# A change to a kernel

A Trainium2 kernel in Tile for eight cores. Each change is traced through the code before it is run; then its result is given, and at the end why.

## The inputs

From the reference program:

~~~python
kernel_name = 'mk_xattn_seq_d1_seqx_r2_03d48e'
~~~

The reference program's inputs, by name, type and shape, before any split over the cores:

~~~text
x: bfloat16 [4, 1024, 1024]
ctx_2048: bfloat16 [4, 1601, 1024]
mask_Bx1xSxS2_ff0: bfloat16 [4, 1, 1024, 1601]
L0_xattn_Wq: bfloat16 [1024, 1024]
L0_xattn_bq: bfloat16 [1024]
L0_xattn_Wk: bfloat16 [1024, 256]
L0_xattn_bk: bfloat16 [256]
L0_xattn_Wv: bfloat16 [1024, 256]
L0_xattn_bv: bfloat16 [256]
L0_xattn_Wo: bfloat16 [1024, 1024]
L0_xattn_bo: bfloat16 [1024]
L0_xattn_gamma: bfloat16 [1024]
L0_xattn_beta: bfloat16 [1024]
~~~

## The kernel

This version passes the check below.

~~~python
from contextlib import ExitStack
from concourse import bass, mybir
from concourse.libnrt import PhysicalAddress, logical_to_physical_core_id
from concourse.kernels.custom_comms.mesh import tile_mesh_allgather_device
from concourse.masks import make_identity
from concourse.replica_groups import get_dma_mask_from_physical
F32 = mybir.dt.float32
BF16 = mybir.dt.bfloat16
AF = mybir.ActivationFunctionType
ALU = mybir.AluOpType
P = 128
S = 1601
NS = 13
H = 1024
LB = 4
EPS = 1e-6
NARMS = 128
PB = 22
PB2 = 17
SCALE = 32 ** -0.5
RZ_LO, RZ_HI = 1e-30, 1e20
MASK_OFF, MASK_LO, MASK_HI = -300.0, -60.0, 20.0
def input_shard_spec():
    return {
        "x": (("core_a", "core_b"), "hbm", None),
        "ctx_2048": (("core_a", "core_b"), None, None),
        "mask_Bx1xSxS2_ff0": (("core_a", "core_b"), None, "hbm", None),
    }
def rows(s):
    return min(P, S - s * P)
def kernel(tc, ins, outs):
    nc = tc.nc
    x = ins["x"][0]
    ctx = ins["ctx_2048"][0]
    mask = ins["mask_Bx1xSxS2_ff0"][0, 0]
    wq, wk, wv, wo = (ins["L0_xattn_W" + c] for c in "qkvo")
    bq, bk, bv, bo = (ins["L0_xattn_b" + c] for c in "qkvo")
    gamma, beta = ins["L0_xattn_gamma"], ins["L0_xattn_beta"]
    out = outs[0]
    outer = ExitStack()
    es = ExitStack()
    with outer:
        const = outer.enter_context(tc.sbuf_pool(name="const", bufs=1))
        late = outer.enter_context(ExitStack())
        ec = es.enter_context
        outer.push(es)
        two = ec(tc.sbuf_pool(name="two", bufs=2))
        four = ec(tc.sbuf_pool(name="four", bufs=4))
        pp = ec(tc.sbuf_pool(name="pp", bufs=PB))
        ps_s = ec(tc.psum_pool(name="ps_s", bufs=3))
        ps_m = ec(tc.psum_pool(name="ps_m", bufs=1))
        x_sb = const.tile([P, LB, H], BF16, name="x_sb")
        wqp = const.tile([P, 2, 8, 4, P], BF16, name="wqp")
        wk_sb = const.tile([P, 8, 256], BF16, name="wk_sb")
        wv_sb = const.tile([P, 8, 256], BF16, name="wv_sb")
        brow = const.tile([10, P], BF16, name="brow")
        bvb = const.tile([P, 256], BF16, name="bvb")
        ctxT = const.tile([P, 8, NS * P], BF16, name="ctxT")
        KT = const.tile([P, 2, NS * P], BF16, name="KT")
        V = const.tile([P, NS + 1, 8, 34], BF16, name="V")
        vlast = const.tile([16, 2, 16, 34], BF16, name="vlast")
        klast = const.tile([P, 2, 64], BF16, name="klast")
        kpat = const.tile([P, 68], BF16, name="kpat")
        biasc = const.tile([P, 10], F32, name="biasc")
        mhalf = const.tile([P, 1], F32, name="mhalf")
        epst = const.tile([P, 1], F32, name="epst")
        rzall = const.tile([P, LB, 32], F32, name="rzall")
        mok = const.tile([P, 2, LB, 2], F32, name="mok")
        mcnt = const.tile([P, 3, LB, 2], F32, name="mcnt")
        ones = const.tile([P, 1], BF16, name="ones")
        okm = const.tile([P, 2 * LB * 32 + 4 * LB], F32, name="okm")
        flags = const.tile([1, 8, 16], F32, name="flags")
        ident = const.tile([P, P], BF16, name="ident")
        blocks = [(i * P, P) for i in range(LB)]
        NB = len(blocks)
        recv = [nc.dram_tensor(f"recv{i}", [8, n, H], BF16) for i, (_, n) in enumerate(blocks)]
        cc = ec(tc.collective(replica_groups=[list(range(8))], shared_outs=[r[:] for r in recv] + [flags[:]], sems=NB + 7))
        ec(tc.manual_schedule())
        early = ExitStack()
        outer.push(early)
        pp2 = early.enter_context(tc.sbuf_pool(name="pp2", bufs=PB2, side="right"))
        ps2 = ExitStack()
        outer.push(ps2)
        ps_x = [ps2.enter_context(tc.psum_pool(name="ps_x", bufs=1))]
        x_r = x.rearrange("(b p) h -> p b h", p=P)
        wq_r = wq[:, :].rearrange("(k p) n -> p k n", p=P)
        wk_r = wk[:, :].rearrange("(k p) n -> p k n", p=P)
        wv_r = wv[:, :].rearrange("(k p) n -> p k n", p=P)
        wo_r = wo[:, :].rearrange("(k p) n -> p k n", p=P)
        ld = nc.sync.dma_start
        ctx_nat = {}
        mask_nat = {}
        wq_st = {}
        def load_ctx(s):
            t = pp2.tile([P, H], BF16, name="q")
            ctx_nat[s] = t
            n = rows(s)
            ld(out=t[:n, :], in_=ctx[s * P : s * P + n, :])
        def load_mask(lb):
            t = two.tile([P, S], BF16, name="maskn")
            mask_nat[lb] = t
            ld(out=t[:], in_=mask[lb * P : (lb + 1) * P, :])
        def load_x(lb):
            ld(out=x_sb[:, lb, :], in_=x_r[:, lb, :])
        def load_wq(c, i):
            t = pp2.tile([P, H], BF16, name="q")
            wq_st[c, i] = t
            ld(out=t[:].rearrange("p (k n) -> p k n", k=2), in_=wq_r[:, 2 * i : 2 * i + 2, c * 512 : c * 512 + 512])
        def perm_wq(c, k, op):
            op(wqp[:, c, k].rearrange("p g (j d) -> p g j d", j=4), wq_st[c, k // 2][:, (k % 2) * 512 : (k % 2) * 512 + 512].rearrange("p (j g d) -> p g j d", j=4, g=4))
        ld(out=brow[0:4, :].rearrange("g (j d) -> g j d", j=4), in_=bq[0:512].rearrange("(j g d) -> g j d", j=4, g=4))
        ld(out=brow[4:8, :].rearrange("g (j d) -> g j d", j=4), in_=bq[512:1024].rearrange("(j g d) -> g j d", j=4, g=4))
        ld(out=brow[8:10, :], in_=bk[:].rearrange("(c n) -> c n", c=2))
        load_ctx(0)
        ld(out=wk_sb[:], in_=wk_r)
        load_x(0)
        for i in range(4):
            load_wq(0, i)
        load_ctx(1)
        load_mask(0)
        load_ctx(2)
        load_ctx(3)
        load_ctx(4)
        ld(out=bvb[:], in_=bv[None, :].to_broadcast([P, 256]))
        ld(out=wv_sb[:], in_=wv_r)
        for s in range(5, 9):
            load_ctx(s)
        load_x(1)
        for i in range(4):
            load_wq(1, i)
        warm = const.tile([P, 512], BF16, name="warm")[:]
        nc.vector.memset(warm, 0.0)
        make_identity(nc, ident[:])
        nc.vector.memset(V[:, :, :, 32:33], 1.0)
        nc.vector.memset(mhalf[:], -0.5)
        nc.vector.memset(ones[:], 1.0)
        nc.vector.memset(epst[:], EPS)
        nc.gpsimd.memset(kpat[:], 0.0)
        for j in range(4):
            nc.gpsimd.memset(kpat[32 * j : 32 * j + 32, :].rearrange("p (g w) -> p g w", w=17)[:, :, 4 * j : 4 * j + 1], 1.0)
        for c in range(2):
            nc.gpsimd.tensor_copy(vlast[:, c, :, 32:33], ident[:16, :16, None])
        xT = {}
        QT = {}
        emT = {}
        onat = {}
        flip = [0]
        now = [-1]
        def misc(shape, dt):
            flip[0] ^= 1
            pool = ps_x[0] if ps_x and flip[0] else ps_m
            return pool.tile(shape, dt, name="m")
        def chunks(n, cost, fn):
            return [(cost, lambda i=i: fn(i)) for i in range(n)]
        def warmup(n):
            t = ps_s.tile([P, 2, 512], F32, name="s")
            for i in range(n):
                nc.tensor.matmul(t[:, i % 2, :], warm[:, 0:P], warm, start=True, stop=True)
        def bias_item():
            t = misc([P, 10], BF16)
            nc.tensor.transpose(t[:], brow[:], ident[:10, :10])
            nc.vector.tensor_copy(biasc[:], t[:])
        def xt_item(lb, op=nc.vector.tensor_copy):
            def f(i):
                t = misc([P, 8, P], BF16)
                for k in range(8):
                    nc.tensor.transpose(t[:, k, :], x_sb[:, lb, k * P : (k + 1) * P], ident[:])
                xT[lb] = four.tile([P, 8, P], BF16, name="xT")
                op(xT[lb][:], t[:])
            return chunks(1, 1024, f)
        def ct_item(s, op=nc.vector.tensor_copy):
            def f(i):
                n = rows(s)
                t = misc([P, 8, P], BF16)
                src = ctx_nat.pop(s)
                for k in range(8):
                    nc.tensor.transpose(t[:, k, :n], src[:n, k * P : (k + 1) * P], ident[:n, :n])
                op(ctxT[:, :, s * P : s * P + n], t[:, :, :n])
            return chunks(1, 1024, f)
        def q_item(lb, c):
            st = {}
            def f(i):
                if i == 0:
                    st["t"] = misc([P, 4, P], F32)
                t = st["t"]
                for k in (2 * i, 2 * i + 1):
                    for g in range(4):
                        nc.tensor.matmul(t[:, g, :], wqp[:, c, k, g, :], xT[lb][:, k, :], start=(g == 0 and k == 0), stop=(g == 3 and k == 7))
                if i == 3:
                    q = two.tile([P, 4, P], BF16, name="QT", bufs=3)
                    QT[lb, c] = q
                    nc.vector.tensor_tensor(q[:], t[:], biasc[:, 4 * c : 4 * c + 4, None].to_broadcast([P, 4, P]), ALU.add)
            return chunks(4, 1024, f)
        def qg_item(lb, c, g):
            def f(i):
                t = misc([P, P], F32)
                for k in range(8):
                    nc.tensor.matmul(t[:], wqp[:, c, k, g, :], xT[lb][:, k, :], start=k == 0, stop=k == 7)
                if g == 0:
                    QT[lb, c] = two.tile([P, 4, P], BF16, name="QT", bufs=3)
                nc.vector.tensor_scalar(QT[lb, c][:, g, :], t[:], biasc[:, 4 * c + g : 4 * c + g + 1], None, ALU.add)
            return chunks(1, 1024, f)
        def k_item(ss, c):
            st = {}
            def f(i):
                if i == 0:
                    st["t"] = misc([P, 4, P], F32)
                t = st["t"]
                s = ss[i]
                n = rows(s)
                for k in range(8):
                    nc.tensor.matmul(t[:, i, :n], wk_sb[:, k, c * P : (c + 1) * P], ctxT[:, k, s * P : s * P + n], start=(i == 0 and k == 0), stop=(i == len(ss) - 1 and k == 7))
                if i == len(ss) - 1:
                    w = sum(rows(a) for a in ss)
                    nc.vector.tensor_scalar(KT[:, c, ss[0] * P : ss[0] * P + w], t[:].rearrange("p a b -> p (a b)")[:, 0:w], biasc[:, 8 + c : 9 + c], None, ALU.add)
                    if ss[-1] == NS - 1:
                        nc.vector.tensor_tensor(klast[:, c, :], kpat[:, 0:64], KT[:, c, S - 1 : S].to_broadcast([P, 64]), ALU.mult)
            return chunks(len(ss), 1024, f)
        v_done = {}
        def v_item(ss, c):
            st = {}
            def f(i):
                if i == 0:
                    st["t"] = misc([P, 4, P], F32)
                t = st["t"]
                s = ss[i]
                n = rows(s)
                for k in range(8):
                    nc.tensor.matmul(t[:n, i, :], ctxT[:, k, s * P : s * P + n], wv_sb[:, k, c * P : (c + 1) * P], start=(i == 0 and k == 0), stop=(i == len(ss) - 1 and k == 7))
                if i == len(ss) - 1:
                    m = len(ss)
                    nc.vector.tensor_tensor(
                        V[:n, ss[0] : ss[0] + m, 4 * c : 4 * c + 4, 0:32],
                        t[:n, 0:m, :].rearrange("p a (h d) -> p a h d", h=4),
                        bvb[:n, None, c * P : (c + 1) * P].to_broadcast([n, m, P]).rearrange("p a (h d) -> p a h d", h=4),
                        ALU.add,
                    )
                    v_done.update({(x, c): now[0] for x in ss if x != NS - 1})
            return chunks(len(ss), 1024, f)
        def vtail_item(c):
            def f(i):
                t = misc([P, 2, P], F32)
                c0 = c * P
                for k in range(8):
                    nc.tensor.matmul(t[64:128, 0, 0:64], ctxT[:, k, S - 65 : S - 1], wv_sb[:, k, c0 + 64 : c0 + 128], start=k == 0, stop=k == 7)
                for k in range(8):
                    nc.tensor.matmul(t[:16, 1, :], ctxT[:, k, S - 1 : S].to_broadcast([P, 16]), wv_sb[:, k, c0 : c0 + P], start=k == 0, stop=k == 7)
                nc.vector.tensor_tensor(
                    V[64:128, NS, 4 * c + 2 : 4 * c + 4, 0:32],
                    t[64:128, 0, 0:64].rearrange("p (h d) -> p h d", h=2),
                    bvb[64:128, c0 + 64 : c0 + 128].rearrange("p (h d) -> p h d", h=2),
                    ALU.add,
                )
                row = two.tile([16, P], BF16, name="vrow", bufs=1)
                nc.vector.tensor_tensor(row[:], t[:16, 1, :], bvb[:16, c0 : c0 + P], ALU.add)
                nc.vector.tensor_tensor(
                    vlast[:, c, :, 0:32].rearrange("p (j g) d -> p j g d", g=4),
                    row[:].rearrange("p (j d) -> p j d", j=4)[:, :, None, :].to_broadcast([16, 4, 4, 32]),
                    ident[:16, :16].rearrange("p (j g) -> p j g", g=4)[:, :, :, None].to_broadcast([16, 4, 4, 32]),
                    ALU.mult,
                )
                v_done[NS - 1, c] = now[0]
            return chunks(1, 1536, f)
        def m_item(lb, half):
            def f(i):
                if half == 0:
                    emT[lb] = four.tile([P, NS + 1, P], BF16, name="emT")
                t = misc([P, 8, P], BF16)
                mk = mask_nat[lb]
                for i in range(8 if half == 0 else 4):
                    s0 = (8 * half + i) * P
                    nc.tensor.transpose(t[:, i, :], mk[:, s0 : s0 + P], ident[:])
                if half == 1:
                    nc.tensor.transpose(t[0:64, 4, :], mk[:, S - 65 : S - 1], ident[:])
                    nc.tensor.transpose(t[64:128, 4, :], mk[:, S - 65 : S - 1], ident[:])
                    nc.tensor.transpose(t[:, 5, :], mk[:, S - 1 : S].to_broadcast([P, P]), ident[:])
                n = 8 if half == 0 else 6
                nc.scalar.activation(emT[lb][:, 8 * half : 8 * half + n, :], t[:, 0:n, :], AF.Exp)
            return chunks(1, 1024 if half == 0 else 896, f)
        def mask_range(lb, i):
            hf, kind = divmod(i, 3)
            m = mask_nat[lb][:, hf * 801 : min(S, hf * 801 + 801)]
            d = two.tile([P, 801], BF16, name="mscr", bufs=1)[:, 0 : min(801, S - hf * 801)]
            acc = mcnt[:, kind, lb, hf : hf + 1]
            if kind == 0:
                nc.vector.tensor_scalar(d, m, MASK_LO, 0.0, ALU.is_lt, ALU.add, accum_out=acc)
            elif kind == 1:
                nc.vector.tensor_scalar(d, m, MASK_OFF, 0.0, ALU.is_le, ALU.add, accum_out=acc)
            else:
                nc.vector.tensor_scalar(d, m, MASK_HI, 0.0, ALU.is_gt, ALU.add, accum_out=acc)
        def mask_ok():
            nc.vector.tensor_tensor(mok[:, 0], mcnt[:, 0], mcnt[:, 1], ALU.is_equal)
            nc.vector.tensor_scalar(mok[:, 1], mcnt[:, 2], 0.0, None, ALU.is_equal)
        phases = [(lb, c) for c in range(2) for lb in range(LB)]
        steps = [(ph, s) for ph in range(8) for s in range(NS)]
        NT = len(steps)
        first = [ph * NS for ph in range(8)]
        s_ps = {}
        p_sb = {}
        def scores(t, fill=0):
            ph, s = steps[t]
            lb, c = phases[ph]
            n = rows(s)
            tl = [ps_s.tile([P, 2, 512], F32, name="s") for _ in range(2)]
            for _ in range(fill):
                nc.tensor.matmul(tl[0][:, 0, :], ident[:], warm, start=True, stop=True)
            if s == NS - 1:
                for j in range(4):
                    r = slice(32 * j, 32 * j + 32)
                    o = slice(64 * (j // 2), 64 * (j // 2) + 64)
                    nc.tensor.matmul(tl[0][o, j % 2, :], KT[r, c, S - 65 : S - 1], QT[lb, c][r].rearrange("p g l -> p (g l)"), start=True, stop=True)
                for g in range(4):
                    nc.tensor.matmul(tl[1][:16, 0, 0:P], klast[:, c, 16 * g : 16 * g + 16], QT[lb, c][:, g, :], start=g == 0, stop=g == 3)
                s_ps[t] = tl
                return
            for j in range(4):
                r = slice(32 * j, 32 * j + 32)
                nc.tensor.matmul(tl[j // 2][:n, j % 2, :], KT[r, c, s * P : s * P + n], QT[lb, c][r].rearrange("p g l -> p (g l)"), start=True, stop=True)
            s_ps[t] = tl
        def expo(t, h):
            ph, s = steps[t]
            n = rows(s)
            pool = pp2 if (t < NS and h == 1) else pp
            p = pool.tile([P, 8, P], BF16, name="q" if pool is pp2 else "p")
            p_sb[t, h] = p
            if s == NS - 1:
                if h == 0:
                    nc.scalar.activation(p[:].rearrange("p a l -> p (a l)"), s_ps[t][0][:].rearrange("p a l -> p (a l)"), AF.Exp, scale=SCALE)
                else:
                    nc.scalar.activation(p[:16, 0, :], s_ps[t][1][:16, 0, 0:P], AF.Exp, scale=SCALE)
                return
            nc.scalar.activation(p[:n].rearrange("p a l -> p (a l)"), s_ps[t][h][:n].rearrange("p a l -> p (a l)"), AF.Exp, scale=SCALE)
        def on_pool(t, h):
            return h == 1 and t < NT - 6 and steps[t][1] != NS - 1 and (t < 13 or t % 2 == 1)
        def mult(t, h):
            ph, s = steps[t]
            lb = phases[ph][0]
            n = rows(s)
            p = p_sb[t, h]
            eng = nc.gpsimd if on_pool(t, h) else nc.vector
            if s == NS - 1:
                if h == 0:
                    eng.tensor_tensor(p[:], p[:], emT[lb][:, s, None, :].to_broadcast([P, 8, P]), ALU.mult)
                else:
                    eng.tensor_tensor(p[:16, 0, :], p[:16, 0, :], emT[lb][:16, NS, :], ALU.mult)
                return
            eng.tensor_tensor(p[:n], p[:n], emT[lb][:n, s, None, :].to_broadcast([n, 8, P]), ALU.mult)
        av_ps = {}
        av_done = {}
        def av_chunk(ph, h, t):
            lb, c = phases[ph]
            s = steps[t][1]
            n = rows(s)
            if s == 0:
                pool = ps_m if (ph, h) == (7, 1) else av_pool[0]
                av_ps[ph, h] = pool.tile([P, 8, 33], F32, name="m")
            a = av_ps[ph, h]
            if s == NS - 1:
                p = p_sb[t, 0]
                q = p_sb[t, 1]
                if h == 1:
                    p_sb.pop((t, 0))
                    p_sb.pop((t, 1))
                o = slice(64 * h, 64 * h + 64)
                for i in range(8):
                    nc.tensor.matmul(a[:, i, :], p[o, i, :], V[o, s + h, 4 * c + 2 * h + i // 4, 0:33], start=False, stop=False)
                nc.tensor.matmul(a[:], q[:16, 0, :], vlast[:, c, 8 * h : 8 * h + 8, 0:33], start=False, stop=True)
            else:
                p = p_sb.pop((t, h))
                for i in range(8):
                    nc.tensor.matmul(a[:, i, :], p[:n, i, :], V[:n, s, 4 * c + 2 * h + i // 4, 0:33], start=(s == 0 and i == 0), stop=False)
            if s == NS - 1:
                if lb not in onat:
                    onat[lb] = four.tile([P, 32, 32], BF16, name="onat")
                h0 = 16 * c + 8 * h
                rz = rzall[:, lb, h0 : h0 + 8, None]
                nc.vector.reciprocal(rz, a[:, :, 32:33])
                nc.vector.tensor_tensor(onat[lb][:, h0 : h0 + 8, :], a[:, :, 0:32], rz.to_broadcast([P, 8, 32]), ALU.mult)
                av_done[ph, h] = now[0]
        oT = {}
        yt = {}
        stt = {}
        L = {}
        def open_late():
            early.close()
            L["one"] = lp = late.enter_context(tc.sbuf_pool(name="late", bufs=1, side="right"))
            L["two"] = late.enter_context(tc.sbuf_pool(name="late2", bufs=2, side="right"))
            for nm, shape in (("wo", [P, 8, H]), ("bo", [P, H]), ("ga", [P, H]), ("be", [P, H])):
                L[nm] = lp.tile(shape, BF16, name="l_" + nm)
            ld(out=L["wo"][:], in_=wo_r)
            for nm, src in (("bo", bo), ("ga", gamma), ("be", beta)):
                ld(out=L[nm][:], in_=src[None, :].to_broadcast([P, H]))
        def ot_part(lb, k0, k1, t, op):
            if lb not in oT:
                oT[lb] = L["two"].tile([P, 8, P], BF16, name="oT", bufs=3)
            o = onat[lb][:].rearrange("p h d -> p (h d)")
            for k in range(k0, k1):
                nc.tensor.transpose(t[:, k - k0, :], o[:, k * P : (k + 1) * P], ident[:])
            op(oT[lb][:, k0:k1, :], t[:, 0 : k1 - k0, :])
        def ot_item(lb, k0, k1):
            return chunks(1, 128 * (k1 - k0), lambda i: ot_part(lb, k0, k1, misc([P, 8, P], BF16), nc.vector.tensor_copy))
        def xb_pre(lb):
            yt[lb] = two.tile([P, H], F32, name="yt", bufs=1)
            nc.gpsimd.tensor_tensor(yt[lb][:], x_sb[:, lb, :], L["bo"][:], ALU.add)
        def op_item(lb, hf):
            st = {}
            cs = slice(hf * 512, hf * 512 + 512)
            def f(i):
                if i == 0:
                    st["t"] = misc([P, 512], F32)
                t = st["t"]
                for k in (2 * i, 2 * i + 1):
                    nc.tensor.matmul(t[:], oT[lb][:, k, :], L["wo"][:, k, cs], start=k == 0, stop=k == 7)
                if i == 3:
                    if hf == 0:
                        stt[lb] = two.tile([P, 2, 6], F32, name="stt")
                    nc.vector.tensor_tensor(yt[lb][:, cs], t[:], yt[lb][:, cs], ALU.add)
                    nc.vector.bn_stats(stt[lb][:, hf, :], yt[lb][:, cs])
                    if hf == 1:
                        finish(lb)
            return chunks(4, 1024, f)
        yc = {}
        def pre_item(hf):
            lb = LB - 1
            st = {}
            cs = slice(hf * 512, hf * 512 + 512)
            def f(i):
                if i == 0:
                    st["t"] = misc([P, 512], F32)
                t = st["t"]
                if i == 0:
                    nc.tensor.matmul(t[:], ident[:], x_sb[:, lb, cs], start=True, stop=False)
                    nc.tensor.matmul(t[:], ident[:], L["bo"][:, cs], start=False, stop=False)
                else:
                    for k in (2 * i - 2, 2 * i - 1):
                        nc.tensor.matmul(t[:], oT[lb][:, k, :], L["wo"][:, k, cs], start=False, stop=k == 3)
                if i == 2:
                    if hf == 0:
                        yc["hi"] = L["one"].tile([P, H], BF16, name="ychi")
                        yc["lo"] = L["one"].tile([P, H], BF16, name="yclo")
                    nc.vector.tensor_copy(yc["hi"][:, cs], t[:])
                    nc.vector.tensor_tensor(yc["lo"][:, cs], t[:], yc["hi"][:, cs], ALU.subtract)
            return chunks(3, 1024, f)
        def yc_add(o, hf):
            cs = slice(hf * 512, hf * 512 + 512)
            nc.tensor.matmul(o, ident[:], yc["hi"][:, cs], start=True, stop=False)
            nc.tensor.matmul(o, ident[:], yc["lo"][:, cs], start=False, stop=False)
        def moments(lb):
            mv = two.tile([P, 2], F32, name="mv")
            nc.vector.bn_aggr(mv[:], stt[lb][:].rearrange("p a b -> p (a b)"))
            ve = two.tile([P, 1], F32, name="ve")
            nc.vector.tensor_scalar(ve[:], mv[:, 1:2], EPS, None, ALU.add)
            rs = two.tile([P, 1], F32, name="rs")
            nc.gpsimd.tensor_tensor(rs[:], ve[:], mhalf[:], ALU.pow)
            return mv, rs
        dveq = []
        def finish(lb):
            y = yt[lb]
            ob = L["two"].tile([P, H], BF16, name="ob")
            st = {}
            def mom():
                st["m"] = moments(lb)
            def center(cs):
                nc.vector.scalar_tensor_tensor(y[:, cs], y[:, cs], st["m"][0][:, 0:1], L["ga"][:, cs], ALU.subtract, ALU.mult)
            def shift(cs):
                nc.vector.scalar_tensor_tensor(ob[:, cs], y[:, cs], st["m"][1][:, 0:1], L["be"][:, cs], ALU.mult, ALU.add)
            dveq.append(mom)
            for f in (center, shift):
                for cs in (slice(0, 512), slice(512, 1024)):
                    dveq.append(lambda f=f, cs=cs: f(cs))
            dveq.append(lambda: gather(lb, ob))
            if lb < LB - 2:
                dveq.append(lambda: xb_pre(lb + 1))
        def gather(blk, ob):
            r0, n = blocks[blk]
            last = blk == NB - 1
            for arm in tc.SwitchCoreId([mybir.EngineType.Pool, mybir.EngineType.SP], n=NARMS):
                rank = arm.logical % 8
                first_id = arm.logical - rank
                phys = [logical_to_physical_core_id(first_id + r, arm.node_id_4, trn_type="TRN2") for r in range(8)]
                masks = [get_dma_mask_from_physical(phys[r], phys[0]) for r in range(8)]
                if rank == 0:
                    nc.sync.dma_start(out=out[0, r0 : r0 + n, :], in_=ob[:n])
                    if blk == 0:
                        cc.wait_entry_barrier(synchronizes=[recv[blk][:]])
                    if not last:
                        total = sum(bin(m).count("1") for m in masks[1:])
                        cc.wait_inc(cc.sems[blk], total, acquire=[recv[blk][:]])
                    for r in range(1, 8):
                        if last:
                            cc.wait_inc(cc.sems[blk + r - 1], bin(masks[r]).count("1"), acquire=[recv[blk][r]])
                        b = (r % 2) * 512 + r0
                        nc.sync.dma_start(out=out[r // 2, b : b + n, :], in_=recv[blk][r])
                else:
                    to = PhysicalAddress.from_phys(phys[0])
                    sem = cc.sems[blk + rank - 1 if last else blk]
                    cc.remote_dma(recv[blk][rank], ob[:n], remote_sem=sem, pid=to.pnc, routing_id=to.rid, dma_engine_mask=masks[rank])
        def true_max_path():
            with ExitStack() as fs:
                fe = fs.enter_context
                sb = fe(tc.sbuf_pool(name="f_sb", bufs=2))
                psa = fe(tc.psum_pool(name="f_psa", bufs=4))
                psb = fe(tc.psum_pool(name="f_psb", bufs=2))
                fe(tc.manual_schedule())
                mine = nc.dram_tensor("f_mine", [LB * P, H], BF16)
                every = nc.dram_tensor("f_every", [8 * LB * P, H], BF16)
                for lb in range(LB):
                    mk = sb.tile([P, S], BF16, name="mk")
                    nc.sync.dma_start(out=mk[:], in_=mask[lb * P : (lb + 1) * P, :])
                    t = psa.tile([P, 8, P], BF16, name="pa")
                    for k in range(8):
                        nc.tensor.transpose(t[:, k, :], x_sb[:, lb, k * P : (k + 1) * P], ident[:])
                    xt = sb.tile([P, 8, P], BF16, name="xt")
                    nc.vector.tensor_copy(xt[:], t[:])
                    on = sb.tile([P, 32, 32], BF16, name="on")
                    for c in range(2):
                        t = psa.tile([P, 4, P], F32, name="pa")
                        for g in range(4):
                            for k in range(8):
                                nc.tensor.matmul(t[:, g, :], wqp[:, c, k, g, :], xt[:, k, :], start=(g == 0 and k == 0), stop=(g == 3 and k == 7))
                        q = sb.tile([P, 4, P], BF16, name="q")
                        nc.vector.tensor_tensor(q[:], t[:], biasc[:, 4 * c : 4 * c + 4, None].to_broadcast([P, 4, P]), ALU.add)
                        for j in range(4):
                            for g in range(4):
                                r = slice(32 * j, 32 * j + 32)
                                sc = sb.tile([P, S], F32, name="sc")
                                for s0 in range(0, S, 512):
                                    n = min(512, S - s0)
                                    t = psa.tile([P, 512], F32, name="pa")
                                    nc.tensor.matmul(t[:, :n], q[r, g, :], KT[r, c, s0 : s0 + n], start=True, stop=True)
                                    nc.vector.scalar_tensor_tensor(sc[:, s0 : s0 + n], t[:, :n], SCALE, mk[:, s0 : s0 + n], ALU.mult, ALU.add)
                                top = sb.tile([P, 1], F32, name="top")
                                nc.vector.tensor_reduce(top[:], sc[:], mybir.AxisListType.X, ALU.max, negate=True)
                                pr = sb.tile([P, S], BF16, name="pr")
                                nc.scalar.activation(pr[:], sc[:], AF.Exp, bias=top[:])
                                pT = sb.tile([P, NS, P], BF16, name="pT")
                                for ss in (range(0, 8), range(8, NS)):
                                    t = psa.tile([P, 8, P], BF16, name="pa")
                                    for i, s in enumerate(ss):
                                        n = rows(s)
                                        nc.tensor.transpose(t[:n, i, :], pr[:, s * P : s * P + n], ident[:])
                                        nc.vector.tensor_copy(pT[:n, s, :], t[:n, i, :])
                                a = psb.tile([P, 33], F32, name="pb")
                                for s in range(NS):
                                    n = rows(s)
                                    nc.tensor.matmul(a[:], pT[:n, s, :], V[:n, s, 4 * c + j, 0:33], start=s == 0, stop=s == NS - 1)
                                rz = sb.tile([P, 1], F32, name="rz")
                                nc.vector.reciprocal(rz[:], a[:, 32:33])
                                nc.vector.tensor_scalar(on[:, 16 * c + 4 * j + g, :], a[:, 0:32], rz[:], None, ALU.mult)
                    t = psa.tile([P, 8, P], BF16, name="pa")
                    for k in range(8):
                        nc.tensor.transpose(t[:, k, :], on[:].rearrange("p h d -> p (h d)")[:, k * P : (k + 1) * P], ident[:])
                    ot = sb.tile([P, 8, P], BF16, name="ot")
                    nc.vector.tensor_copy(ot[:], t[:])
                    y = sb.tile([P, H], F32, name="y")
                    st = sb.tile([P, 2, 6], F32, name="st")
                    nc.vector.tensor_tensor(y[:], x_sb[:, lb, :], L["bo"][:], ALU.add)
                    for hf in range(2):
                        cs = slice(hf * 512, hf * 512 + 512)
                        t = psa.tile([P, 512], F32, name="pa")
                        for k in range(8):
                            nc.tensor.matmul(t[:], ot[:, k, :], L["wo"][:, k, cs], start=k == 0, stop=k == 7)
                        nc.vector.tensor_tensor(y[:, cs], t[:], y[:, cs], ALU.add)
                        nc.vector.bn_stats(st[:, hf, :], y[:, cs])
                    mv = sb.tile([P, 2], F32, name="mv")
                    nc.vector.bn_aggr(mv[:], st[:].rearrange("p a b -> p (a b)"))
                    rs = sb.tile([P, 1], F32, name="rs")
                    nc.vector.tensor_scalar(rs[:], mv[:, 1:2], EPS, None, ALU.add)
                    nc.gpsimd.tensor_tensor(rs[:], rs[:], mhalf[:], ALU.pow)
                    nc.vector.scalar_tensor_tensor(y[:], y[:], mv[:, 0:1], L["ga"][:], ALU.subtract, ALU.mult)
                    ob = sb.tile([P, H], BF16, name="ob")
                    nc.vector.scalar_tensor_tensor(ob[:], y[:], rs[:, 0:1], L["be"][:], ALU.mult, ALU.add)
                    nc.sync.dma_start(out=mine[lb * P : (lb + 1) * P, :], in_=ob[:])
                tile_mesh_allgather_device(tc, every[:], mine[:], replica_groups=[list(range(8))])
                nc.sync.dma_start(out=out[:, :, :].rearrange("b l h -> (b l) h"), in_=every[:])
        NZ = LB * 32
        fl = {}
        def check_z(c0, c1):
            z = rzall[:].rearrange("p a h -> p (a h)")[:, c0:c1]
            nc.gpsimd.tensor_scalar(okm[:, c0:c1], z, RZ_LO, None, ALU.is_ge)
            nc.gpsimd.tensor_scalar(okm[:, NZ + c0 : NZ + c1], z, RZ_HI, None, ALU.is_le)
        def check_early():
            check_z(0, NZ - 16)
            nc.gpsimd.tensor_copy(okm[:, 2 * NZ :], mok[:].rearrange("p a b c -> p (a b c)"))
        def check_last():
            check_z(NZ - 16, NZ)
            okr = okm[:, 0 : 2 * NZ].rearrange("p (a z) -> p a z", a=2)
            ok = const.tile([P, 2], F32, name="oke")
            fl["ok"] = ok
            nc.vector.tensor_reduce(ok[:, 0:1], okr[:, :, 0 : NZ - 16], mybir.AxisListType.XY, ALU.min)
            nc.vector.tensor_reduce(ok[:, 1:2], okm[:, 2 * NZ :], mybir.AxisListType.X, ALU.min)
            okr = okm[:, 0 : 2 * NZ].rearrange("p (a z) -> p a z", a=2)
            okl = const.tile([P, 1], F32, name="okl")
            nc.vector.tensor_reduce(okl[:], okr[:, :, NZ - 16 : NZ], mybir.AxisListType.XY, ALU.min)
            nc.vector.tensor_tensor(okl[:], okl[:], fl["ok"][:, 0:1], ALU.mult)
            okb = const.tile([P, 1], BF16, name="okb")
            nc.vector.tensor_tensor(okb[:], okl[:], fl["ok"][:, 1:2], ALU.mult)
            fl["okb"] = okb
        def send_flag():
            t = ps_m.tile([1, 1], F32, name="m")
            nc.tensor.matmul(t[:], fl["okb"][:], ones[:], start=True, stop=True)
            mine = const.tile([1, 16], F32, name="mine")
            nc.vector.tensor_copy(mine[:], t[:].to_broadcast([1, 16]))
            cc.remote_dma_broadcast_einops(flags[:], mine[:], remote_sem=cc.sems[NB + 6], repeat="R p f -> S p R f")
        def recv_flag():
            cc.wait_inc(cc.sems[NB + 6], 16, acquire=[flags[:]])
            low = const.tile([1, 1], F32, name="low")
            nc.vector.tensor_reduce(low[:], flags[:, :, 0], mybir.AxisListType.X, ALU.min)
            bad = const.tile([1, 1], mybir.dt.int32, name="bad")
            nc.vector.tensor_scalar(bad[:], low[:], float(P), None, ALU.is_lt)
            return bad
        def run(item):
            for _, f in item:
                f()
        warmup(10)
        bias_item()
        run(ct_item(0))
        run(k_item([0], 0))
        run(xt_item(0))
        for k in range(8):
            perm_wq(0, k, nc.vector.tensor_copy if k % 2 == 0 else nc.scalar.copy)
        run(q_item(0, 0))
        scores(0)
        work = []
        def add(e, d, item, ready=None):
            work.append([e, d, item, ready])
        for t in range(11):
            add(t, t + 1 if t < 4 else t, k_item([t + 2], 0))
            if t + 3 < NS:
                add(t, t + 1 if t < 4 else t, ct_item(t + 3))
            if t == 4:
                add(t, t + 1, xt_item(1))
            if t in (5, 6, 8, 9):
                add(t, t + 1, qg_item(1, 0, (5, 6, 8, 9).index(t)))
        made = {}
        def mark(key, item):
            c, f = item[-1]
            def g():
                f()
                made[key] = now[0]
            item[-1] = (c, g)
            return item
        def after(key, gap=2, also=None):
            return lambda: now[0] >= made.get(key, 999) + gap and (also is None or also())
        def done(ph):
            return lambda: av_done.get((ph, 1), 999) < now[0]
        quads = [(0, 1, 2, 3), (4, 5, 6, 7), (8, 9, 10, 11), (12,)]
        add(11, 12, m_item(1, 0))
        add(11, 13, m_item(1, 1))
        for ss in ((0, 1), (2, 3), (4, 5), (6, 7)):
            add(11, 99, v_item(ss, 0))
        add(13, 99, xt_item(2))
        for ss in ((8, 9), (10, 11), (12,)):
            add(11, 99, v_item(ss, 0))
        add(11, 99, vtail_item(0))
        add(17, 24, q_item(2, 0))
        add(21, 25, m_item(2, 0))
        add(21, 26, m_item(2, 1))
        add(23, 35, xt_item(3))
        add(26, 48, k_item(quads[0], 1))
        add(27, 37, q_item(3, 0))
        add(32, 38, m_item(3, 0))
        add(32, 39, m_item(3, 1))
        add(34, 50, q_item(0, 1))
        add(36, 53, k_item(quads[1], 1))
        add(39, 54, v_item(quads[0], 1))
        add(44, 57, k_item(quads[2], 1))
        add(47, 58, v_item(quads[1], 1))
        add(50, 61, k_item(quads[3], 1))
        add(52, 63, q_item(1, 1))
        add(54, 66, v_item(quads[2], 1))
        add(57, 68, v_item(quads[3], 1))
        add(57, 69, vtail_item(1))
        add(60, 76, q_item(2, 1))
        add(65, 999, mark("o0", ot_item(0, 0, 8)), done(4))
        add(65, 999, op_item(0, 0), after("o0"))
        add(65, 999, op_item(0, 1))
        add(70, 999, mark("o3", ot_item(3, 0, 4)))
        add(73, 89, q_item(3, 1))
        add(74, 999, pre_item(0))
        add(74, 999, pre_item(1))
        add(78, 999, mark("o1", ot_item(1, 0, 8)), done(5))
        add(78, 999, op_item(1, 0), after("o1"))
        add(78, 999, op_item(1, 1))
        add(91, 999, mark("o2", ot_item(2, 0, 8)), done(6))
        add(91, 999, op_item(2, 0), after("o2", 1, lambda: not dveq))
        add(91, 999, op_item(2, 1))
        av = [(ph, h, ph * NS + s) for ph in range(8) for h in range(2) for s in range(NS) if (ph, h) != (7, 1)]
        av7 = [(7, 1, 7 * NS + s) for s in range(NS)]
        side = {}
        def at(t, f, *a):
            side.setdefault(t, []).append((f, a))
        for s in range(9, NS):
            at(s - 8, load_ctx, s)
        at(4, load_mask, 1)
        for i in range(8):
            at(14 + i, perm_wq, 1, i, nc.vector.tensor_copy)
        at(12, load_x, 2)
        at(12, load_x, 3)
        at(18, load_mask, 2)
        at(28, load_mask, 3)
        for lb in range(LB):
            at(50 + 6 * lb, load_mask, lb)
            for i in range(6):
                at(54 + 6 * lb + i, mask_range, lb, i)
        at(78, mask_ok)
        at(NT - 4, check_early)
        at(63, xb_pre, 0)
        av_pool = []
        AV_START = 12
        def v_ok(a, t):
            return v_done.get((steps[a[2]][1], phases[a[0]][1]), 999) < t
        opening = [False]
        partial = [False]
        def av_ready(a, t):
            ph, h, ta = a
            lag = 4 if on_pool(ta, h) else 3 - (h == 0 and steps[ta][1] != NS - 1)
            if t >= NT - 6:
                lag = 2
            return t >= AV_START and ta + lag <= t and v_ok(a, t) and (ta != first[ph] or (ph, h) == (7, 1) or (opening[0] and max(av_done.values(), default=-1) < t))
        def run_av(t, n):
            used = 0
            while av and n > 0 and av_ready(av[0], t):
                if not av_pool:
                    if partial[0]:
                        return used
                    ps2.close()
                    ps_x.clear()
                    av_pool.append(ec(tc.psum_pool(name="ps_a", bufs=1)))
                av_chunk(*av.pop(0))
                used += 400
                n -= 1
            while av7 and n > 0 and not work and av_ready(av7[0], t):
                av_chunk(*av7.pop(0))
                used += 400
                n -= 1
            return used
        def step_work(t, budget):
            now[0] = t
            for f, a in side.get(t, ()):
                f(*a)
            ended = 0
            for _ in range(2 if t >= first[7] else 1):
                if dveq:
                    dveq.pop(0)()
            backlog = len(p_sb)
            eager = t >= first[6] and (not work or not av or av[0][0] < 7)
            opening[0] = False
            left = budget - run_av(t, 5 if eager else 2 if backlog < 18 or t >= first[7] else 3 if backlog < 26 else 4)
            while work:
                e, d, item, ready = work[0]
                late_ = any(w[1] <= t for w in work)
                if not late_ and (e > t or left < 512 or (ready and not ready()) or ended >= (3 if ps_x else 1)):
                    break
                c, f = item.pop(0)
                f()
                left -= c
                partial[0] = bool(item)
                if not item:
                    work.pop(0)
                    ended += 1
            opening[0] = True
            left -= run_av(t, max(1, int(left // 400)))
            return budget - left
        def p_room(t, h):
            cap = PB - 1
            while sum(1 for k in p_sb if not (k[0] < NS and k[1] == 1)) >= cap and not (t < NS and h == 1):
                if av and v_ok(av[0], 998) and (av_pool or not partial[0]):
                    if not av_pool:
                        run_av(t, 1)
                    else:
                        av_chunk(*av.pop(0))
                else:
                    run(work.pop(0)[2])
                    partial[0] = False
        now[0] = 0
        for f, a in side.pop(0, ()):
            f(*a)
        expo(0, 0)
        run(ct_item(1))
        expo(0, 1)
        run(m_item(0, 0))
        run(k_item([1], 0))
        scores(1)
        run(m_item(0, 1))
        run(ct_item(2))
        mult(0, 0)
        for t in range(1, NT):
            if t == 40:
                open_late()
            p_room(t, 0)
            expo(t, 0)
            mult(t - 1, 1)
            used = step_work(t, 1200 if t > NS and steps[t][1] == NS - 1 else 2500)
            if t + 1 < NT:
                scores(t + 1, max(0, -(-(1300 - used) // 512)) if steps[t][1] != NS - 1 else 0)
            p_room(t, 1)
            expo(t, 1)
            mult(t, 0)
        mult(NT - 1, 1)
        lb = LB - 1
        while work or dveq:
            while dveq:
                dveq.pop(0)()
            if work:
                run(work.pop(0)[2])
        sq = two.tile([P, 1], F32, name="sq")
        nc.scalar.activation(sq[:], epst[:], AF.Sqrt)
        both = ps_s.tile([P, 2, 512], F32, name="s")
        yp = [both[:, 0, :]]
        spare = both[:, 1, :]
        yc_add(yp[0], 0)
        def dummy(n):
            for _ in range(n):
                nc.tensor.matmul(spare, ident[:], x_sb[:, 0, 0:512], start=True, stop=True)
        dummy(2)
        while len(av) > 1:
            av_chunk(*av.pop(0))
        dummy(2)
        while av:
            av_chunk(*av.pop(0))
        yp.append(ps_s.tile([P, 2, 512], F32, name="s")[:, 0, :])
        yc_add(yp[1], 1)
        while len(av7) > 1:
            av_chunk(*av7.pop(0))
        stt[lb] = two.tile([P, 2, 6], F32, name="stt")
        fresh = ps_s.tile([P, 2, 8, P], BF16, name="s")
        for k0 in (4, 6):
            ot_part(lb, k0, k0 + 2, fresh[:, (k0 - 4) // 2], nc.scalar.copy)
            if av7:
                av_chunk(*av7.pop(0))
            for hf in range(2):
                for k in (k0, k0 + 1):
                    nc.tensor.matmul(yp[hf], oT[lb][:, k, :], L["wo"][:, k, hf * 512 : hf * 512 + 512], start=False, stop=k == 7)
                if k0 == 6:
                    nc.vector.bn_stats(stt[lb][:, hf, :], yp[hf])
        mv = two.tile([P, 2], F32, name="mv")
        nc.vector.bn_aggr(mv[:], stt[lb][:].rearrange("p a b -> p (a b)"))
        sd = two.tile([P, 1], F32, name="sd")
        nc.scalar.activation(sd[:], mv[:, 1:2], AF.Sqrt, bias=epst[:])
        rs = two.tile([P, 1], F32, name="rs")
        nc.vector.reciprocal(rs[:], sd[:])
        nm = two.tile([P, 1], F32, name="nm")
        nc.vector.scalar_tensor_tensor(nm[:], mv[:, 0:1], -1.0, rs[:], ALU.mult, ALU.mult)
        ob = L["two"].tile([P, H], BF16, name="ob")
        nn = L["two"].tile([P, H], BF16, name="oT", bufs=3)
        y = two.tile([P, H], F32, name="yt", bufs=1)
        A, B, C = slice(0, 512), slice(512, 768), slice(768, 1024)
        nc.scalar.activation(nn[:, C], yp[1][:, 256:512], AF.Identity, scale=rs[:, 0:1], bias=nm[:, 0:1])
        nc.scalar.activation(nn[:, B], yp[1][:, 0:256], AF.Identity, scale=rs[:, 0:1], bias=nm[:, 0:1])
        nc.gpsimd.tensor_tensor(nn[:, C], nn[:, C], L["ga"][:, C], ALU.mult)
        nc.gpsimd.tensor_tensor(ob[:, C], nn[:, C], L["be"][:, C], ALU.add)
        nc.vector.scalar_tensor_tensor(y[:, A], yp[0], mv[:, 0:1], L["ga"][:, A], ALU.subtract, ALU.mult)
        nc.vector.scalar_tensor_tensor(ob[:, A], y[:, A], rs[:, 0:1], L["be"][:, A], ALU.mult, ALU.add)
        nc.vector.tensor_tensor(nn[:, B], nn[:, B], L["ga"][:, B], ALU.mult)
        nc.vector.tensor_tensor(ob[:, B], nn[:, B], L["be"][:, B], ALU.add)
        check_last()
        gather(NB - 1, ob)
        send_flag()
        bad = recv_flag()
        es.close()
        unsafe = nc.values_load(bad[0:1, 0:1], min_val=0, max_val=1, skip_runtime_bounds_check_because="the comparison yields 0 or 1")
        with tc.If(unsafe != 0, preferred_fallthrough_block=False):
            true_max_path()
~~~

## The check

Each version is built for the chip and then run in the instruction-level simulator with its race detector on. The run must end, and the outputs must be finite and agree with the reference within bounds. A version can fail by a data race, a semaphore race, a deadlock, NaN or inf, wrong values, a read of memory that it has not written, or a refusal by the build. The simulator fills memory that was never written with NaN and refuses most reads of bytes that still belong to an earlier tile. Tile gives a tile its slot at its first write; tiles of one tag take their slots in the order in which the code first writes them, while other ready work may be reordered; a deadlock over slots is found when the kernel is built. The race detector takes semaphore waits and drains, with what follows from them, as order. Queue order serves between TensorE's matmuls and transposes, except in the row-tile case below; on another engine it does not order a compute instruction's write after an earlier compute instruction's read, whatever the distance. It also counts as data races, when nothing orders them, two engines on one PSUM bank and 32-partition quadrant, reads included; two matmuls from different row tiles of one tiling mode into one bank and quadrant; and two Pool instructions in which different Q7 cores both read or both write the same 16 partitions, the cores being counted from each operand's start partition. A wait on an engine's compute instruction covers its earlier compute instructions. Most reads of SBUF or PSUM bytes last written under another tensor's name are refused, padding included.

## Change 1, to the kernel above

~~~diff
--- before.py
+++ after.py
@@ -317,18 +317,20 @@
                 r = slice(32 * j, 32 * j + 32)
                 nc.tensor.matmul(tl[j // 2][:n, j % 2, :], KT[r, c, s * P : s * P + n], QT[lb, c][r].rearrange("p g l -> p (g l)"), start=True, stop=True)
             s_ps[t] = tl
+        def in_pp2(t, h):
+            return h == 1 and t < NS + 4 and t != NS - 1
         def expo(t, h):
             ph, s = steps[t]
             n = rows(s)
-            pool = pp2 if (t < NS and h == 1) else pp
+            if s == NS - 1 and h == 1:
+                p = p_sb[t, h] = two.tile([16, P], BF16, name="p16", bufs=3)
+                nc.scalar.activation(p[:], s_ps[t][1][:16, 0, 0:P], AF.Exp, scale=SCALE)
+                return
+            pool = pp2 if in_pp2(t, h) else pp
             p = pool.tile([P, 8, P], BF16, name="q" if pool is pp2 else "p")
             p_sb[t, h] = p
             if s == NS - 1:
-                if h == 0:
-                    nc.scalar.activation(p[:].rearrange("p a l -> p (a l)"), s_ps[t][0][:].rearrange("p a l -> p (a l)"), AF.Exp, scale=SCALE)
-                else:
-                    nc.scalar.activation(p[:16, 0, :], s_ps[t][1][:16, 0, 0:P], AF.Exp, scale=SCALE)
-                return
+                n = P
             nc.scalar.activation(p[:n].rearrange("p a l -> p (a l)"), s_ps[t][h][:n].rearrange("p a l -> p (a l)"), AF.Exp, scale=SCALE)
         def on_pool(t, h):
             return h == 1 and t < NT - 6 and steps[t][1] != NS - 1 and (t < 13 or t % 2 == 1)
@@ -342,7 +344,7 @@
                 if h == 0:
                     eng.tensor_tensor(p[:], p[:], emT[lb][:, s, None, :].to_broadcast([P, 8, P]), ALU.mult)
                 else:
-                    eng.tensor_tensor(p[:16, 0, :], p[:16, 0, :], emT[lb][:16, NS, :], ALU.mult)
+                    eng.tensor_tensor(p[:], p[:], emT[lb][:16, NS, :], ALU.mult)
                 return
             eng.tensor_tensor(p[:n], p[:n], emT[lb][:n, s, None, :].to_broadcast([n, 8, P]), ALU.mult)
         av_ps = {}
@@ -364,7 +366,7 @@
                 o = slice(64 * h, 64 * h + 64)
                 for i in range(8):
                     nc.tensor.matmul(a[:, i, :], p[o, i, :], V[o, s + h, 4 * c + 2 * h + i // 4, 0:33], start=False, stop=False)
-                nc.tensor.matmul(a[:], q[:16, 0, :], vlast[:, c, 8 * h : 8 * h + 8, 0:33], start=False, stop=True)
+                nc.tensor.matmul(a[:], q[:], vlast[:, c, 8 * h : 8 * h + 8, 0:33], start=False, stop=True)
             else:
                 p = p_sb.pop((t, h))
                 for i in range(8):
@@ -694,7 +696,7 @@
             at(s - 8, load_ctx, s)
         at(4, load_mask, 1)
         for i in range(8):
-            at(14 + i, perm_wq, 1, i, nc.vector.tensor_copy)
+            at(13 + i // 2, perm_wq, 1, i, nc.vector.tensor_copy)
         at(12, load_x, 2)
         at(12, load_x, 3)
         at(18, load_mask, 2)
@@ -737,12 +739,7 @@
             return used
         def step_work(t, budget):
             now[0] = t
-            for f, a in side.get(t, ()):
-                f(*a)
             ended = 0
-            for _ in range(2 if t >= first[7] else 1):
-                if dveq:
-                    dveq.pop(0)()
             backlog = len(p_sb)
             eager = t >= first[6] and (not work or not av or av[0][0] < 7)
             opening[0] = False
@@ -761,10 +758,17 @@
                     ended += 1
             opening[0] = True
             left -= run_av(t, max(1, int(left // 400)))
+            for f, a in side.get(t, ()):
+                f(*a)
+            for _ in range(2 if t >= first[7] else 1):
+                if dveq:
+                    dveq.pop(0)()
             return budget - left
         def p_room(t, h):
             cap = PB - 1
-            while sum(1 for k in p_sb if not (k[0] < NS and k[1] == 1)) >= cap and not (t < NS and h == 1):
+            if in_pp2(t, h):
+                return
+            while sum(1 for k in p_sb if not in_pp2(*k) and (k[1] == 0 or steps[k[0]][1] != NS - 1)) >= cap:
                 if av and v_ok(av[0], 998) and (av_pool or not partial[0]):
                     if not av_pool:
                         run_av(t, 1)
~~~

### Trace

1. Hunks in order.
(a) `expo`: new `in_pp2(t, h)`; tiles h=1 of t=13..16 move from tag "p" (22 slots) to tag "q" (17 slots); the s=12, h=1 tile becomes `two.tile([16, P], ..., name="p16", bufs=3)`; for s=12, h=0 `n = P`.
(b) `mult`: s=12, h=1 operands become `p[:]`.
(c) `av_chunk`: stationary operand becomes `q[:]`.
(d) `perm_wq(1, i)` moves from steps 14..21 to 13..16, two per step.
(e) `step_work`: the side calls and the `dveq` pops move behind work and AV.
(f) `p_room`: returns at once for "q" tiles, and its count leaves out "q" and "p16" tiles.

2. Shapes of p16. `expo` writes all of `p[:]`, [16, 128], from `s_ps[t][1][:16, 0, 0:P]`, which the four `klast` matmuls wrote. `mult` runs on the vector engine, since `on_pool` requires `steps[t][1] != NS - 1`; its operands `p[:]` and `emT[lb][:16, NS, :]` both start at partition 0, so both lie in one quadrant. The matmul contracts 16 rows of `q[:]` with 16 rows of `vlast`. Every byte read was written under the name p16. For h=0, `n = P` gives `p[:128]` from `s_ps[t][0][:128]`, the same access as the removed branch.

3. Does "q" run out of slots? The initial loads are ctx 0, wq(0,0..3), ctx 1..4, ctx 5..8, wq(1,0..3): 1+4+4+4+4 = 17, exactly full. Before `expo(0, 1)`, ctx 0 and 1 have been transposed and wq(0,·) permuted, so 6 slots are free in code order. At t=4 the loop has loaded ctx 12 and transposed through 7: 5 ctx, 4 wq and p(0..4,1) make 14. One `ct_item` of slack makes 15. At t=9 ctx 12 is transposed: 10 + 4 = 14. At t=11: 12 + 4 = 16. t=12 adds none, since `t != NS - 1`.

4. Continue with no AV release counted at all. At the end of step 13, `perm_wq(1,0)` and `(1,1)` read `wq_st[1,0]` for the last time, and only afterwards comes `expo(13, 1)`: 13 + 3 = 16. At t=14: 14 + 2. At t=15: 15 + 1. At t=16: 16 + 0. The peak is 16 of 17. The pairing `13 + i // 2` matches `k // 2` in `perm_wq`, and each pair stands before the expo that needs its slot. No slot cycle arises here, provided a free slot may be any one of the 17. That is how the passing order must already work, because p(9,1) is first written long before wq(1,0) is permuted at 14.

5. Does a "q" tile outlive `early.close()` in `open_late` at t=40? Now p(16,1) belongs to phase 1, h=1, s=3, so AV must have gone that far. "p" tiles made by the end of t=39: 40 with h=0, plus h=1 for t=17..39 without 25 and 38, which is 21; 61 in all. The loop `while sum(...) >= cap` with cap 21 leaves at most 21 after the next expo, so at least 40 have been popped. `av` is consumed in list order: (0,0) pops 12, (0,1) pops "q" tiles and then (12,0), (1,0) pops 12. That is 25 "p" pops before (1,1) begins with its four "q" tiles. Forty pops lie beyond them. The last reader of p(16,1) is therefore emitted before the close.

6. "p" has 22 slots and at most 21 live. The filter `not in_pp2(*k) and (k[1] == 0 or steps[k[0]][1] != NS - 1)` counts exactly the tiles that `expo` draws from `pp`. At t=12, h=1 the function goes into the loop test with 13 tiles and does nothing.

7. p16 has three slots. The fourth tile comes at t=51 and needs p16 of phase 0 read; step 5 has it popped before 40. In general a phase makes 13 + 12 = 25 "p" tiles and at most 21 are live, so at the end of phase ph the phase ph-3 is long consumed. The last, at t=103, needs phase 4's, likewise gone.

8. Space, since the total is near the limit. Bytes per partition, padded to 32: const 80960; two 16032 + 768 for p16 = 16800; four 8192 + 14336 + 8192 = 30720; pp 22·2048 = 45056; right side, late 26624 + 10240 = 36864 (more than pp2's 34816). The sum is 210400. The Trainium skill's SBUF page gives 224 − 16 = 208 KiB, 212992 bytes. It fits with about 2,400 left.

9. Side calls now come after work. Does any work item read a load not yet issued? ctx 9..12 are issued at the ends of steps 1..4; `ct_item(9)` has e=6. Mask 1 is issued at 4; `m_item(1, 0)` has e=11. x blocks 2 and 3 are issued at the end of 12; `xt_item(2)` has e=13 and stands behind every item that could be late at 12, so the `e > t` break holds it. Mask 2 at 18 against e=21; mask 3 at 28 against 32. `mask_range(lb, 0)` comes four steps after its load. `perm_wq` ends at 16, `q_item(0, 1)` starts near 34. `xb_pre(0)` at 63 precedes `op_item(0, 0)`, which waits for `done(4)`, and phase 4 ends at t=64. No early use.

10. Moved `dveq`. `op_item(0, 1)` may now have `mom` popped in the very step T0 that appended it; it stands after the `bn_stats` in code, so the dependency is tracked. Seven entries finish by T0+6, the last being `xb_pre(1)`. Could `op_item(1, 0)` reach `yt[1]` sooner? Between them lie ot(3), q(3,1), two pre items and o1: 12 chunks, at most two big ones a step, then the gap of 2 and two steps for its own four chunks, roughly T0+9 or later. For block 2, `lambda: not dveq` stands directly in front. The final loop empties `dveq` before each item.

11. `check_early` at step 100 reads rzall columns 0..111, including phase 6. It now comes after that step's AV, and from 78 on `eager` allows five chunks a step while `av[0][0] < 7`, with a lag of at most 4; phase 6 ends at t=90. Its writes precede the read.

12. Weighing. No new PSUM access, semaphore or cross-core traffic appears; order of gathers is unchanged. The riskiest new access is p(16,1) in `pp2` ahead of `early.close()`, closed by `while sum(...) >= cap`, with the 17-slot count next, closed by `at(13 + i // 2, ...)`. The remaining doubt is the schedule shift from the altered `p_room` count. The forecast is that the version passes.

Verdict before the run: it passes the check (chance of passing: 88 in 100).

### Result

The version passed the check.

## Why change 1 passed

A near version deadlocked:

~~~text
concourse.bass_interp.DeadlockException: Deadlock detected!
Tile q_889 (needed by I-890, InstActivation from kernel.py::334) is waiting for a slot of tag 'q' (without tag= or offset=, a tile's tag is its name) of pool 'pp2' (bufs=17); all of that tag's slots are held by q_181, q_183, q_185, q_187, q_312, q_392, q_426, q_460, q_516, q_559, q_602, q_644, q_676, q_718, q_751, q_796, q_858.
If the tiles on a line above must be live at the same time, raise bufs= for their tag or give some of them another tag.
Core 0, ins I-893, InstActivation from kernel.py::334 deadlocked waiting for instruction I-890, InstActivation from kernel.py::334 to start in instruction I-893
[cut]
~~~

From that version to this one:

~~~diff
--- before.py
+++ after.py
@@ -697,5 +697,5 @@
         at(4, load_mask, 1)
         for i in range(8):
-            at(14 + i, perm_wq, 1, i, nc.vector.tensor_copy)
+            at(13 + i // 2, perm_wq, 1, i, nc.vector.tensor_copy)
         at(12, load_x, 2)
         at(12, load_x, 3)
~~~

The tightest place is the 17-slot tag `q` while the four `wq(1, i)` tiles still wait for `perm_wq`. Under `in_pp2`, the h=1 tiles of t=0..11 and 13..16 also draw from it.

After t=11 there are 12 + 4 = 16 tiles. `at(13 + i // 2, perm_wq, 1, i, ...)` emits both reads of one `wq` tile at the end of each step 13..16, before that step's `expo(t, 1)`. The totals then stay 13+3, 14+2, 15+1, 16+0.

The near version has `at(14 + i, ...)`, one read per step. After `expo(13, 1)` all 17 slots are held, which fits the message: q_181, q_183, q_185, q_187 are likely the `wq` tiles, the other 13 likely the h=1 tiles of t=0..11 and 13. The refused q_889 is then likely that of t=14.

Step 14 reads only the first half of `wq(1, 0)`; the second read comes in step 15. Ahead of it on the vector engine stands `mult(14, 1)`, since `on_pool` is false for even t from 13 on. It needs q_889, so the cycle closes.

The deciding rule comes from the message: a tile waits until a slot of its tag is released, and all 17 were held. Tile found this while building, so nothing reached a chip.

The trace in hindsight. The forecast was right. Steps 3 and 4 decided it: they counted 12 + 4 = 16 at t=11 and 16 at each of t=13..16, and named `13 + i // 2` as what keeps the count down. The near run confirms this.

Step 7 is false in "In general a phase makes 13 + 12 = 25 "p" tiles": phase 0 makes 13 and phase 1 makes 13 + 8 = 21. The slot conclusion stands, since the fourth p16 tile comes only in phase 3.

Step 4's premise that a free slot may be any of the 17 was inferred from the passing order, and step 10's T0+9 was an estimate; the pass settles the build's slots and this schedule's order in the simulator.

To carry over. When tiles move into a tag that staging tiles still occupy, count the live tiles step by step. Check that each staging tile's last read is emitted before the first write needing its slot, and not behind an instruction that waits for that write on the same engine.
